# A change to a kernel

A Trainium2 kernel in raw Bass. Each change is traced through the code before it is run; then its result is given, and at the end why.

## The inputs

From the reference program:

~~~python
kernel_name = 'mk_decoder_postln_d2_seqx_r8_cc5f71'
~~~

The reference program's inputs, by name, type and shape:

~~~text
x: float32 [32, 64, 128]
ctx_1024: float32 [32, 64, 128]
mask_1x1xSxS2_bk1: bool [1, 1, 64, 64]
L0_attn_Wq: float32 [128, 128]
L0_attn_bq: float32 [128]
L0_attn_Wk: float32 [128, 128]
L0_attn_bk: float32 [128]
L0_attn_Wv: float32 [128, 128]
L0_attn_bv: float32 [128]
L0_xattn_W_Q: float32 [128, 128]
L0_xattn_W_K: float32 [128, 128]
L0_xattn_W_V: float32 [128, 128]
L0_xattn_W_O: float32 [128, 128]
L0_ffn_gate_w: float32 [64, 128]
L0_ffn_w_gate: float32 [64, 96, 128]
L0_ffn_w_up: float32 [64, 96, 128]
L0_ffn_w_down: float32 [64, 128, 96]
L1_attn_wq: float32 [128, 128]
L1_attn_bq: float32 [128]
L1_attn_wk: float32 [128, 128]
L1_attn_bk: float32 [128]
L1_attn_wv: float32 [128, 128]
L1_attn_bv: float32 [128]
L1_attn_wo: float32 [128, 128]
L1_attn_bo: float32 [128]
L1_xattn_Wq: float32 [128, 128]
L1_xattn_bq: float32 [128]
L1_xattn_Wk: float32 [128, 128]
L1_xattn_bk: float32 [128]
L1_xattn_Wv: float32 [128, 128]
L1_xattn_bv: float32 [128]
L1_xattn_Wo: float32 [128, 128]
L1_xattn_bo: float32 [128]
L1_ffn_sg: float32 [352, 128]
L1_ffn_su: float32 [352, 128]
L1_ffn_sd: float32 [128, 352]
L1_ffn_rg: float32 [7, 352, 128]
L1_ffn_ru: float32 [7, 352, 128]
L1_ffn_rd: float32 [7, 128, 352]
L1_ffn_wr: float32 [7, 128]
L1_ffn_rb: float32 [7]
~~~

## The kernel

This version passes the check below. Parts that the changes do not touch are left out, as marked.

~~~python
from contextlib import ExitStack
import numpy as np
import concourse.bass as bass
from concourse import mybir
B, T, D, H = 32, 64, 128, 16
DK = D // H
NT = B * T
P = 128
NP = NT // P
G = 4
NC = NP // G
CW = G * P
# ... lines 13 to 20 left out
R1 = 7
# ... lines 22 to 37 left out
         "iota": 16, "moe_up": 16, "moe_upb": 16, "moe_down": 16, "ffn": 2 * 16}
SLOTS = 4 * CW
NBLOCK = R1 * 4
ROW = D + 2
MORE = R1
NTILE = NC + R1 + MORE
# ... lines 44 to 49 stand in the diff
def constants():
    c = {}
    c["ident"] = np.eye(P, dtype=np.float32)
    b, t = np.arange(P) // T, np.arange(P) % T
    same = b[:, None] == b[None, :]
    ok = same & (t[:, None] <= t[None, :])
# ... lines 56 to 73 left out
    c["count_to"] = np.repeat(np.arange(MORE)[None, :], P, 0).astype(np.float32)
# ... lines 75 to 87 left out
def build(nc, d, out, upto=6):
    ctx = ExitStack()
    with ctx:
        def sb(name, shape, dt=F32):
            return ctx.enter_context(nc.sbuf_tensor(name, shape, dt))
        sems = {}
        def S(name):
            if name not in sems:
                sems[name] = ctx.enter_context(nc.semaphore(name.replace(".", "_")))
            return sems[name]
        big = [ctx.enter_context(nc.psum_tensor(f"big{i}", [P, 1024], F32)) for i in range(2)]
# ... lines 99 to 117 left out
        stats = sb("stats", [P, NP, 6])
        mv = sb("mv", [P, NP, 2])
        veps = sb("veps", [P, NP])
        rstd = sb("rstd", [P, NP])
# ... lines 122 to 125 left out
        packed = {k: sb(k, [P, sum(n for _, n in cols)]) for k, cols in PACKS.items()}
        def place(k, name):
            at = 0
            for other, n in PACKS[k]:
                if other == name:
                    return packed[k][:, at:at + n]
                at += n
# ... lines 133 to 146 left out
        negm = sb("negm", [P, NP])
# ... lines 148 to 160 left out
        def masked(*at):
            return [pv(a, HH * CW).rearrange("p (m t) -> p m t", m=HH) for a in at]
# ... lines 163 to 184 left out
        hp = [rv(8384 + i * 1024, 1024).rearrange("p (c t) -> p c t", c=2) for i in range(3)]
        h_full = [pv(8384 + i * 1024 + 512, 512) for i in range(3)]
# ... lines 187 to 190 left out
        back = [flat_v[:, i * 2 * CW:(i + 1) * 2 * CW].rearrange("p (n r h) -> p n r h", r=2, n=G) for i in range(NC)]
# ... lines 192 to 244 left out
        LB = {"x0": (None,) * 4, "lin": tuple(f"L1_attn_b{c}" for c in "qkvo"),
              "x1": tuple(f"L1_xattn_b{c}" for c in "qkvo")}
        LAG = {"x0": 2, "x1": 2, "lin": 1}
        SEQ = ["a0", "x0", "moe", "lin", "x1", "ffn"][:upto]
        LAST = SEQ[-1]
        ORD = {L: n for n, L in enumerate(i for i in SEQ if i in attn_layers)}
        XORD = {L: n for n, L in enumerate(i for i in SEQ if i in ("x0", "x1"))}
        XG = {"a0": NC, "x0": NP // 2, "moe": NC, "lin": NP // 2, "x1": NP // 2, "ffn": NC}
        LN0 = {L: sum(XG[i] for i in SEQ[:SEQ.index(L)]) for L in SEQ}
        scaled = [i for i in SEQ if XG[i] == NC or i == "x1"]
        RS0 = {L: sum(XG[i] for i in scaled[:scaled.index(L)]) for L in scaled}
# ... lines 256 to 259 left out
        def xt_wait(eng, L, ch):
            Lb = before(L)
            eng.wait_ge(S("ln.xT_ready"), LN0[Lb] + (ch + 1) * XG[Lb] // NC)
# ... lines 263 to 273 left out
        NJ = NTILE * 3
        def chunk_of(n):
            return SHARED_AT.index(n) if n in SHARED_AT else None
        def nth(n):
            return ROUTED_AT.index(n) if n in ROUTED_AT else None
# ... lines 279 to 296 left out
        slot_of = {}
        turn = {"big": 0, "one": 0}
        rotate = {"big": [0, 1], "one": [0, 1, 2, 3]}
        def take(pe, kind, job, sem, count, at=None):
            n = len(rotate[kind])
            i = rotate[kind][turn[kind] % n] if at is None else at
            turn[kind] += at is None
            if (kind, i) in reader:
                pe.wait_ge(S(reader[kind, i][0]), reader[kind, i][1])
            reader[kind, i] = (sem, count)
            slot_of[job] = (big if kind == "big" else one)[i]
            return slot_of[job]
        @block.tensor
        def _(pe):
# ... lines 311 to 313 left out
            def a0():
# ... lines 315 to 344 left out
                for ch in range(NC):
                    pe.wait_ge(S("a0.e_ready"), ch + 1)
                    o = take(pe, "one", ("a0.sum", ch), "a0.rinv", ch + 1)
                    mm(o[:, 0:G], cst["same_batch"], rsum[:, ch * G:ch * G + G], start=True, stop=True).then_inc(S("a0.sum_psum"), 1)
# ... lines 349 to 357 left out
            def xTr(L, g):
# ... lines 359 to 361 left out
                pe.wait_ge(S("ln.x_ready"), LN0[L] + g + 1)
# ... lines 363 to 365 left out
                last.then_inc(S("ln.xT_psum"), 1)
            def proj(L, c, ch, src):
                w = W[LW[L]["qk".index(c)]]
                o = take(pe, "one", (L, c, ch), f"{L}.{c}_out", ch + 1)
                mm(o[:], w, src[:, ch * CW:ch * CW + CW], start=True, stop=True).then_inc(S(f"{L}.{c}_psum"), 1)
            def vjob(L, ch, src):
                o = take(pe, "one", (L, "v", ch), "attn.v_out", NC * ORD[L] + ch + 1)
                for i in range(G):
                    for u in range(2):
                        at = batch_at(ch * G + i, u)
# ... lines 376 to 396 left out
            def attention(L):
                lin = L == "lin"
                src = xT if lin else ctxT
# ... lines 400 to 422 left out
                def scores(r):
# ... lines 424 to 432 left out
                    for half, u in tiles4:
                        at = batch_at(r, u)
# ... lines 435 to 481 left out
                for i in steps(L):
# ... lines 483 to 509 left out
                    if now:
                        pv = take(pe, "one", (L, "pv", e), "attn.o_raw", done(L, e))
# ... lines 512 to 515 left out
                    at = e if lin else i
                    if at in (2, 4):
                        queries(L, at // 2 + 1)
                    if (e + 1) % 2 == 0 and 0 <= (e + 1) // 2 < NC:
                        vjob(L, (e + 1) // 2, src)
# ... lines 521 to 528 left out
            def turn_keys(c):
                pe.wait_ge(S("moe.sel"), c + 1)
                o = take(pe, "one", ("moe.kT", c), "moe.keys", c + 1)
                for i in range(G):
                    for u in range(2):
                        r = slice(T * u, T * u + T)
# ... lines 535 to 537 left out
            def moe():
                turn_keys(NC - 1)
                pe.wait_ge(S("moe.listed"), NC)
                o = take(pe, "one", "moe.both", "moe.best", 1)
# ... lines 542 to 546 left out
                o = take(pe, "one", "moe.tok", "moe.toks", 1)
# ... lines 548 to 551 left out
                def tokens_turned(g):
                    if g == 0:
                        for half, name in enumerate(("moe.xg_first", "moe.xg0")):
                            o = take(pe, "one", ("moe.xd", 0, half), "moe.xdT", half + 1)
# ... lines 556 to 560 left out
                    o = take(pe, "one", ("moe.xd", g), "moe.xdT", g + 2)
# ... lines 562 to 565 left out
                def hidden(q):
# ... lines 567 to 570 left out
                    for g in (4 * q, 4 * q + 2):
                        pe.wait_ge(S("moe.xdT"), q + 2 if g else 1)
                        o = take(pe, "one", ("moe.h", g), "moe.h", g // 2 + 1)
# ... lines 574 to 579 left out
                def hidden_turned(g):
                    pe.wait_ge(S("moe.h"), 2 * g + 2)
                    o = take(pe, "one", ("moe.ht", g), "moe.hT", g + 1)
# ... lines 583 to 585 left out
                def lower(g):
                    if g == 0:
                        ldone("moe_down")
                    elif g == 2:
                        pe.wait_ge(S("ld_moe_down2"), 16)
                    pe.wait_ge(S("moe.hT"), g + 1)
                    o = take(pe, "one", ("moe.y", g), "moe.yf", g + 1)
# ... lines 593 to 598 left out
                def back_to_tokens(b):
# ... lines 600 to 602 left out
                    if q == 0:
                        if ch % 2 == 0:
                            take(pe, "big", ("moe.o2", ch // 2), "ln.summed", LN0["moe"] + ch + 2)
# ... lines 606 to 645 left out
            def route(c):
                pe.wait_ge(S("ffn.sofar"), c + 1)
                o = take(pe, "one", ("ffn.pos", c), "ffn.row", c + 1)
                t = slice(c * G, c * G + G)
                mm(o[:, 0:G * R1], upperb[:], selb[:, t, :].rearrange("p n e -> p (n e)"), start=True, stop=False)
                mm(o[:, 0:G * R1], onesb[:], sofar[:, t, :].rearrange("p n e -> p (n e)"), start=False, stop=True).then_inc(S("ffn.pos_psum"), 1)
            def passes(o, weights, data, start, stop):
                for i, (a_, b_) in enumerate(PASSES):
# ... lines 654 to 656 left out
            def count():
                pe.wait_ge(S("ffn.all_sofar"), 1)
                o = take(pe, "one", "ffn.count", "ffn.flag", 1)
                mm(o[:, 0:R1], onesb[:], sofar[:, NP, :], start=True, stop=True).then_inc(S("ffn.count_psum"), 1)
            def turn_in(n):
                k = nth(n)
                pe.wait_ge(S(f"ffn.xg{k % 2}"), 16 * (k // 2 + 1))
                o = take(pe, "one", ("ffn.x", n), "ffn.xs_low", n + 1, at=2)
                for i in range(G):
                    last = nc.tensor.transpose(o[:, i * P:i * P + P], xin[k % 2][:, i, 0:D], cst["ident"])
                last.then_inc(S("ffn.x_psum"), 1)
            def down(j):
                n, c = j // 3, j % 3
                k, e = CUTS[c][1], weights_of(n)
                if c == 0:
                    take(pe, "one", ("ffn.acc", n), "ffn.acc_sb", n + 1, at=n % 2)
# ... lines 673 to 679 stand in the diff
                passes(slot_of["ffn.acc", n][:], w, [hp[c][0:k, i, :] for i in range(2)], c == 0, c == 2).then_inc(S("ffn.d_psum"), 1)
            def turn_back(n):
                pe.wait_ge(S("ffn.acc_sb"), n + 1)
                o = take(pe, "one", ("ffn.yt", n), *(("ffn.shared", chunk_of(n) + 1) if n in SHARED_AT else ("ffn.y_out", nth(n) + 1)), at=3)
                for i in range(G):
                    last = nc.tensor.transpose(o[:, i * P:i * P + P], acc[:, i * P:i * P + P], cst["ident"])
                last.then_inc(S("ffn.yt_psum"), 1)
            def unit(j):
                n, c = j // 3, j % 3
                if j < NJ:
# ... lines 690 to 694 left out
                    o = take(pe, "big", ("ffn.gu", j), "ffn.gu_read", j + 1)
# ... lines 696 to 705 left out
                if c == 2 and n == NTILE - 1:
                    turn_back(n - 1)
            def ffn():
                route(NC - 1)
                for j in range(3, NJ + 2):
                    unit(j)
# ... lines 712 to 723 stand in the diff
                        last = mm(o[:, g % 2 * 512:g % 2 * 512 + 512], cst["ident"], back[g][:, :, r, :], start=False, stop=r == 1, skip_group_check=True)
                    last.then_inc(S("ffn.sum_psum"), 1)
            def context_keys(L, chunks):
                for ch in chunks:
                    proj(L, "k", ch, ctxT)
            for L in SEQ:
# ... lines 730 to 735 left out
                elif L == "moe":
                    moe()
                elif L == "ffn":
# ... lines 739 to 743 left out
        def dve_ln_a(dve, link, L, g, src, n):
            t = slice(g * n, g * n + n)
            if src is not None:
                nc.vector.tensor_tensor(s[:, t, :], src, (s if L in ("lin", "x1") else x)[:, t, :], ALU.add).then_inc(S("ln.summed"), 1)
            dve.wait_ge(S("ln.summed"), LN0[L] + g + 1)
            for i in range(n):
                last = nc.vector.bn_stats(stats[:, g * n + i, :], s[:, g * n + i, :])
            link(last)
            for i in range(n):
                last = nc.vector.bn_aggr(mv[:, g * n + i, :], stats[:, g * n + i, :])
            last.then_inc(S("ln.stats"), 1)
        def dve_ln_b(dve, L, g, n):
            dve.wait_ge(S("ln.rstd"), RS0[L] + g + 1)
            for k in range(g * n, g * n + n):
                last = nc.vector.tensor_scalar(x[:, k, :], s[:, k, :], mv[:, k, 0:1], rstd[:, k:k + 1], ALU.subtract, ALU.mult)
            last.then_inc(S("ln.x_ready"), 1)
        @block.vector
        def _(dve):
            chain = [0]
            def link(ins):
                chain[0] += 1
                ins.then_inc(S("dve_chain"), 1)
                dve.wait_ge(S("dve_chain"), chain[0])
            v = nc.vector
            def a0():
                for ch in range(NC):
                    cs = slice(ch * CW, ch * CW + CW)
                    dve.wait_ge(S("a0.k_psum"), ch + 1)
                    v.tensor_scalar(kT0[:, cs], slot_of["a0.k", ch][:], bcol["L0_attn_bk"], None, ALU.add).then_inc(S("a0.k_out"), 1)
                    dve.wait_ge(S("a0.v_psum"), ch + 1)
                    v.tensor_tensor(v0[:, cs].rearrange("p (g d) -> p g d", g=G), slot_of["a0.v", ch][:].rearrange("p (g d) -> p g d", g=G),
                                    brow["L0_attn_bv"].unsqueeze(1).to_broadcast([P, G, D]), ALU.add).then_inc(S("a0.v_out"), 1)
                for ch in range(NC):
                    cs = slice(ch * CW, ch * CW + CW)
                    dve.wait_ge(S("a0.s_psum"), ch + 1)
                    v.tensor_tensor(sm0[:, cs].rearrange("p (g d) -> p g d", g=G), slot_of["a0.s", ch][:].rearrange("p (g d) -> p g d", g=G),
                                    cst["causal_add"].unsqueeze(1).to_broadcast([P, G, P]), ALU.add).then_inc(S("a0.masked"), 1)
# ... lines 781 to 790 left out
                for ch in range(NC):
                    dve.wait_ge(S("a0.mb_psum"), ch + 1)
                    v.tensor_scalar(negm[:, ch * G:ch * G + G], slot_of["a0.mb", ch][:, 0:G], -float(D) ** -0.5, None, ALU.mult)\
                        .then_inc(S("a0.negm"), 1)
                dve.wait_ge(S("ld_x"), LOADS["x"])
                v.tensor_scalar(maskneg[:], mask8[:], NEG, None, ALU.mult).then_inc(S("maskneg"), 1)
                for ch in range(NC):
                    dve.wait_ge(S("a0.sum_psum"), ch + 1)
                    v.reciprocal(rinv[:, ch * G:ch * G + G], slot_of["a0.sum", ch][:, 0:G]).then_inc(S("a0.rinv"), 1)
                    dve.wait_ge(S("a0.o_psum"), ch + 1)
                    dve.wait_ge(S("a0.rinv"), ch + 1)
                    for i in range(G):
                        k = ch * G + i
                        last = v.scalar_tensor_tensor(out=s[:, k, :], in0=slot_of["a0.o", ch][:, i * P:i * P + P], scalar=rinv[:, k:k + 1],
                                                      in1=x[:, k, :], op0=ALU.mult, op1=ALU.add)
                    last.then_inc(S("ln.summed"), 1)
# ... lines 807 to 815 left out
            def features(ch):
                for c, dst in (("k", kl[ch % 2]), ("q", qs[:, ch % 2])):
                    dve.wait_ge(S(f"lin.{c}_out"), ch + 1)
                    v.scalar_tensor_tensor(out=dst, in0=dst, scalar=1.0, in1=rl["kq".index(c)], op0=ALU.min, op1=ALU.add)\
                        .then_inc(S(f"lin.{c}_features"), 1)
            def start_stage(L, ch):
                if L == "lin" and ch < 2:
                    features(ch)
                elif L == "moe":
# ... lines 825 to 827 left out
                elif L == "ffn":
                    choose_two(ch)
            def attention(L):
# ... lines 831 to 854 left out
                def values_in(c):
# ... lines 856 to 858 left out
                    for u in range(2):
                        r = slice(T * u, T * u + T)
                        dst = vbd[r, c % 2, :, :, u * VC:u * VC + DK]
                        src = slot_of[L, "v", c][r].rearrange("p (g h d) -> p g h d", g=G, h=H)
                        if LB[L][2] is None:
                            last = v.tensor_copy(dst, src)
                        else:
                            bias = brow[LB[L][2]][r, :].rearrange("p (h d) -> p h d", h=H).unsqueeze(1).to_broadcast([T, G, H, DK])
                            last = v.tensor_tensor(dst, src, bias, ALU.add)
# ... lines 868 to 918 left out
            def choose_experts(g):
# ... lines 920 to 931 left out
                v.tensor_tensor(ex0[:, t, :], lg[:, t, :], m8[:, t, 0:1].to_broadcast([P, G, E0]), ALU.subtract).then_inc(S("moe.less"), 1)
# ... lines 933 to 956 left out
            def choose_two(g):
# ... lines 958 to 963 left out
                v.tensor_tensor(lg1[:, :, 0:R1], slot_of["ffn", "lg", g][:, 0:G * 8].rearrange("p (g e) -> p g e", g=G)[:, :, 0:R1],
                                rbrow.unsqueeze(1).to_broadcast([P, G, R1]), ALU.add).then_inc(S("ffn.lg"), 1)
# ... lines 966 to 969 left out
                v.tensor_tensor(wn1[:, t, 0:R1], lg1[:, :, 0:R1], m81[:, :, 0:1].to_broadcast([P, G, R1]), ALU.subtract).then_inc(S("ffn.gap"), 1)
# ... lines 971 to 985 left out
            def slots(g):
                t = slice(g * G, g * G + G)
                dve.wait_ge(S("ffn.pos_psum"), g + 1)
                v.tensor_tensor(row1, slot_of["ffn.pos", g][:, 0:G * R1].rearrange("p (n e) -> p n e", e=R1),
                                cst["expert_at"].unsqueeze(1).to_broadcast([P, G, R1]), ALU.add).then_inc(S("ffn.row"), 1)
# ... lines 991 to 995 left out
                v.scalar_tensor_tensor(out=slot[:, 0, t], in0=rowsum, scalar=1.0, in1=rowmax, op0=ALU.subtract, op1=ALU.subtract)
# ... lines 997 to 999 left out
                link(v.tensor_reduce(wsum[:, t], wtwo, X, ALU.add))
# ... lines 1001 to 1003 left out
                link(v.tensor_tensor(wtwo, wtwo, wone, ALU.subtract))
                if g >= 1:
                    dve.wait_ge(S("ffn.scattered"), 16 * 2 * G * g)
                v.tensor_reduce(stage[:, :, 1, D], wone, X, ALU.add)
                v.tensor_reduce(stage[:, :, 0, D], wtwo, X, ALU.add)
                v.tensor_copy(stage[:, :, :, D + 1], cst["dest"].rearrange("p (n r) -> p n r", r=2)[:, t, :]).then_inc(S("ffn.slots"), 1)
            def share_out():
# ... lines 1011 to 1015 left out
                link(v.tensor_tensor_scan(upto_, flags, zcol[0:1].to_broadcast([1, R1 * 3]), 0.0, ALU.add, ALU.add))
                link(v.tensor_tensor(rank, upto_, flags, ALU.subtract))
                def over_all(ap):
                    return ap.unsqueeze(1).to_broadcast([1, MORE, R1 * 3])
                link(v.tensor_tensor(hit, over_all(rank), cst["count_to"][0:1].unsqueeze(2).to_broadcast([1, MORE, R1 * 3]), ALU.is_equal))
                link(v.tensor_tensor(hit, hit, over_all(flags), ALU.mult))
                for i, (name, base) in enumerate((("more_expert", 0.0), ("more_block", float(NBLOCK)))):
                    m = slice(i * MORE, i * MORE + MORE)
                    tmp = (other, hit)[i]
                    link(v.tensor_tensor(tmp, hit, over_all(cst[name][0:1]), ALU.mult))
                    link(v.tensor_reduce(found[:, m], tmp, X, ALU.add))
                    last = v.tensor_scalar(more[:, m], found[:, m], base, None, ALU.add)
                last.then_inc(S("ffn.more"), 1)
            def moe():
# ... lines 1030 to 1034 left out
                v.tensor_scalar(toks, slot_of["moe.tok"][:, 0:16], -1.0, float(NT), ALU.mult, ALU.add).then_inc(S("moe.toks"), 1)
# ... lines 1036 to 1046 left out
                def tokens_in(g):
# ... lines 1048 to 1054 left out
                    t = slice(4 * g, 4 * g + 4)
                    for n in range(4 * g, 4 * g + 4):
                        last = v.tensor_tensor(wsl4[:, n, :], xg[:, n, D + 4 * n:D + 4 * n + 4], cst["own_expert"], ALU.mult)
                    link(v.tensor_reduce(wsum[:, t], xg[:, t, D:D + E0], X, ALU.add))
                    v.tensor_reduce(wsl[:, t], wsl4[:, t, :], X, ALU.add)
# ... lines 1060 to 1066 left out
                def in_three(g):
# ... lines 1068 to 1070 left out
                    t = slice(4 * g, 4 * g + 4)
                    link(v.tensor_copy(yp[:, t, 0, :], y3))
                    link(v.tensor_tensor(r3, y3, yp[:, t, 0, :], ALU.subtract))
                    link(v.tensor_copy(yp[:, t, 1, :], r3))
                    v.tensor_tensor(yp[:, t, 2, :], r3, yp[:, t, 1, :], ALU.subtract).then_inc(S("moe.yp"), 1)
# ... lines 1076 to 1100 left out
            def split_low(k, parts=("gu", "dn")):
# ... lines 1102 to 1104 left out
                if "gu" in parts:
                    dve.wait_ge(S("ffn.w_high"), 2 * k + 1)
                    v.tensor_tensor(gur, gu, whigh[e][:, 0:2 * I1].bitcast(F32), ALU.subtract).then_inc(S("ffn.w_split"), 1)
                if "dn" in parts:
                    dve.wait_ge(S("ffn.w_high"), 2 * k + 2)
                    v.tensor_tensor(dnr, dn, whigh[e][:, 2 * I1:].bitcast(F32), ALU.subtract).then_inc(S("ffn.dn_split"), 1)
            def x_low(n):
                dve.wait_ge(S("ffn.xs_high"), n + 1)
                if n in SHARED_AT:
                    g = chunk_of(n)
                    dve.wait_ge(S("ln.xT_ready"), LN0["x1"] + 2 * g + 2)
                    v.tensor_tensor(xs[n % 2][:, 1, :], xT[:, g * CW:g * CW + CW], xs[n % 2][:, 0, :].bitcast(F32), ALU.subtract)\
                        .then_inc(S("ffn.xs_low"), 1)
                    return
                v.tensor_tensor(xs[n % 2][:, 1, :], slot_of["ffn.x", n][:], xs[n % 2][:, 0, :].bitcast(F32), ALU.subtract)\
                    .then_inc(S("ffn.xs_low"), 1)
            def slots_taken(n):
                k = nth(n)
# ... lines 1123 to 1126 left out
                else:
                    link(v.tensor_scalar(rowmax, to, 2 * NT - 0.5, float(CW), ALU.is_gt, ALU.mult))
                    v.tensor_tensor(dest[:, k, :], to, rowmax, ALU.add).then_inc(S("ffn.taken"), 1)
            def shared_in(n):
                g = chunk_of(n)
                dve.wait_ge(S("ffn.yt_psum"), n + 1)
                t = slice(g * G, g * G + G)
                v.tensor_tensor(s[:, t, :], slot_of["ffn.yt", n][:].rearrange("p (n d) -> p n d", n=G), x[:, t, :], ALU.add)\
                    .then_inc(S("ffn.shared"), 1)
            def unit(j):
# ... lines 1137 to 1141 left out
                v.tensor_tensor(h_full[c][0:k], sil[j % 2][0:k, :], slot_of["ffn.gu", j][0:k, 512:1024], ALU.mult).then_inc(S("ffn.gu_read"), 1)
                dve.wait_ge(S("ffn.gu_read"), j + 1)
                v.tensor_copy(hp[c][0:k, 0, :], h_full[c][0:k]).then_inc(S("ffn.h_high"), 1)
                if not low_by_pool(n, c):
                    dve.wait_ge(S("ffn.h_high"), j + 1)
                    v.tensor_tensor(hp[c][0:k, 1, :], h_full[c][0:k], hp[c][0:k, 0, :].bitcast(F32), ALU.subtract).then_inc(S("ffn.h_low"), 1)
# ... lines 1148 to 1162 left out
                if c == 1 and n - 2 in SHARED_AT:
                    shared_in(n - 2)
            def ffn():
                slots(NC - 1)
                for j in range(2, NJ):
                    unit(j)
# ... lines 1169 to 1189 stand in the diff
            link(v.memset(vbd[:].rearrange("p a g h c -> p (a g h c)"), 0.0))
            v.memset(vbd[0:64, :, :, :, DK:DK + 1].rearrange("p a g h c -> p (a g h) c"), 1.0)
            v.memset(vbd[64:128, :, :, :, VC + DK:VC + DK + 1].rearrange("p a g h c -> p (a g h) c"), 1.0).then_inc(S("set_up"), 1)
            dve.wait_ge(S("ld_first"), LOADS["first"])
            v.tensor_copy(identb[:], cst["ident"])
            v.tensor_copy(first_row[:], cst["first_row"])
# ... lines 1196 to 1200 left out
        def _(act):
            chain = [0]
            def link(ins):
                chain[0] += 1
                ins.then_inc(S("act_chain"), 1)
                act.wait_ge(S("act_chain"), chain[0])
            a = nc.scalar.activation
            def xT_out(L, g):
                if L == LAST:
                    return
                n = NP // XG[L]
                act.wait_ge(S("ln.xT_psum"), LN0[L] + g + 1)
                a(xT[:, g * n * P:(g + 1) * n * P], slot_of[L, "xT", g][:, 0:n * P], ACT.Copy).then_inc(S("ln.xT_ready"), 1)
            def a0():
                for ch in range(NC):
                    act.wait_ge(S("a0.q_psum"), ch + 1)
                    a(qT0[:, ch * CW:ch * CW + CW], slot_of["a0.q", ch][:], ACT.Identity, bias=bcol["L0_attn_bq"]).then_inc(S("a0.q_out"), 1)
# ... lines 1218 to 1220 left out
                for ch in range(NC):
                    act.wait_ge(S("a0.negm"), ch + 1)
                    for i in range(G):
                        k = ch * G + i
                        last = a(sm0[:, k * P:k * P + P], sm0[:, k * P:k * P + P], ACT.Exp, bias=negm[:, k:k + 1], scale=float(D) ** -0.5,
# ... lines 1226 to 1230 left out
            def keys_out(L, ch):
                act.wait_ge(S(f"{L}.k_psum"), ch + 1)
                dst, src = kT[:, ch * CW:ch * CW + CW], slot_of[L, "k", ch][:]
                if LB[L][1] is None:
                    a(dst, src, ACT.Copy).then_inc(S(f"{L}.k_out"), 1)
                else:
                    a(dst, src, ACT.Identity, bias=bcol[LB[L][1]]).then_inc(S(f"{L}.k_out"), 1)
            def queries_out(L, ch):
# ... lines 1239 to 1242 left out
                dst, src = qs[:, i, :], slot_of[L, "q", ch][:]
                if LB[L][0] is None:
                    a(dst, src, ACT.Copy).then_inc(S(f"{L}.q_out"), 1)
                else:
                    a(dst, src, ACT.Identity, bias=bcol[LB[L][0]]).then_inc(S(f"{L}.q_out"), 1)
            def features_out(ch):
                for n, (c, dst) in enumerate((("k", kl[ch % 2]), ("q", qs[:, ch % 2]))):
# ... lines 1250 to 1254 left out
                    b, src = bcol[LB["lin"][1 - n]], slot_of["lin", c, ch][:]
                    a(dst, src, ACT.Exp, bias=b)
                    a(rl[n], src, ACT.Relu, bias=b).then_inc(S(f"lin.{c}_out"), 1)
            def queries_masked(L, ch, part):
                if part == 0:
# ... lines 1260 to 1265 left out
                    elif L == "x0":
                        act.wait_ge(S("a0.s_psum" if ch == 0 else "a0.o_psum"), NC)
                    elif L == "x1":
                        act.wait_ge(S("attn.e_psum"), pairs_done("lin", G * (ch + 3) - 1))
                for m in range(4 * part, 4 * part + 4):
                    last = a(qx[L][ch % 2][:, m, :], qs[:, ch % 2, :], ACT.Copy, scale=cst["head_of"][:, m:m + 1])
                if part == 1:
                    last.then_inc(S("attn.qx"), 1)
            def start_stage(L, ch):
# ... lines 1275 to 1278 left out
                elif L in attn_layers and ch < 2:
                    queries_out(L, ch)
            def exp_logits(ch):
                t = slice(ch * G, ch * G + G)
# ... lines 1283 to 1291 left out
            def attention(L):
                lin = L == "lin"
                lag = LAG[L]
                def probs(p):
# ... lines 1296 to 1298 left out
                    a(PT[:, p % 2].rearrange("p h t -> p (h t)"), slot_of[L, "e", p][:], ACT.Exp, scale=float(DK) ** -0.5)\
                        .then_inc(S("attn.p_ready"), 1)
                for i in steps(L):
# ... lines 1302 to 1327 left out
                    if now:
# ... lines 1329 to 1331 left out
                        dst, src = oraw[:, e % 2].rearrange("p g t -> p (g t)"), slot_of[L, "pv", e][:]
                        if lin:
                            a(dst, src, ACT.Identity, bias=cst["den_eps"]).then_inc(S("attn.o_raw"), 1)
                        else:
                            a(dst, src, ACT.Copy).then_inc(S("attn.o_raw"), 1)
                    at = e if lin else i
                    if at in (2, 4):
                        if lin:
                            features_out(at // 2 + 1)
                        else:
                            queries_out(L, at // 2 + 1)
# ... lines 1343 to 1345 left out
                    elif i < NQ:
# ... lines 1347 to 1349 left out
                    if L == "x0" and "moe" in SEQ:
# ... lines 1351 to 1353 left out
                        elif e == 8:
                            exp_logits(1)
                        elif e == 9:
# ... lines 1357 to 1365 left out
            def moe():
                exp_logits(NC - 1)
                keys_in(NC - 1)
                for q in range(4):
# ... lines 1370 to 1379 left out
                    for i in range(4):
                        n = 4 * q + i
                        last = a(yf[:, i * P:i * P + P], slot_of["moe.y", q][:, i * P:i * P + P], ACT.Copy, scale=wsl[:, n:n + 1])
# ... lines 1383 to 1393 left out
            def split_high(k, parts=("gu", "dn")):
                if k < E1:
# ... lines 1396 to 1398 left out
                    elif k == 1:
# ... lines 1400 to 1410 left out
            def x_high(n):
# ... lines 1412 to 1415 left out
                if n in SHARED_AT:
                    g = chunk_of(n)
                    act.wait_ge(S("ln.xT_ready"), LN0["x1"] + 2 * g + 2)
                    src = xT[:, g * CW:g * CW + CW]
                else:
                    act.wait_ge(S("ffn.x_psum"), nth(n) + 1)
                    src = slot_of["ffn.x", n][:]
                a(xs[n % 2][:, 0, :], src, ACT.Copy).then_inc(S("ffn.xs_high"), 1)
            def gaps(g):
                act.wait_ge(S("ffn.gap"), g + 1)
                t = slice(g * G, g * G + G)
                a(wn1[:, t, 0:R1], wn1[:, t, 0:R1], ACT.Exp).then_inc(S("ffn.exp"), 1)
                act.wait_ge(S("ln.x_ready"), LN0["x1"] + 2 * g + 2)
# ... lines 1429 to 1438 left out
            def y_out(n):
                k = nth(n)
# ... lines 1441 to 1444 left out
                for i in range(G):
                    last = a(yb[k % 2][:, i, :], slot_of["ffn.yt", n][:, i * P:i * P + P], ACT.Copy, scale=wslot[:, k, i:i + 1])
                last.then_inc(S("ffn.y_out"), 1)
            def unit(j):
# ... lines 1449 to 1451 left out
                if j >= 2:
                    act.wait_ge(S("ffn.gu_read"), j - 1)
# ... lines 1454 to 1466 left out
                    acc_out(n - 1)
            def ffn():
                gaps(NC - 1)
                for j in range(2, NJ):
                    unit(j)
                acc_out(NTILE - 1)
# ... lines 1473 to 1484 stand in the diff
                    if "x0" in SEQ:
                        for ch in (0, 1):
                            keys_out("x0", ch)
                    act.wait_ge(S("ld_first"), LOADS["first"])
                    a0()
                elif L == "moe":
                    moe()
                elif L == "ffn":
# ... lines 1493 to 1496 left out
        def _(pl):
            chain = [0]
            def link(ins):
                chain[0] += 1
                ins.then_inc(S("pool_chain"), 1)
                pl.wait_ge(S("pool_chain"), chain[0])
            g_ = nc.gpsimd
# ... lines 1504 to 1509 stand in the diff
                    g_.tensor_tensor(rstd[:, t], veps[:, t], mhalf[:, t], ALU.pow).then_inc(S("ln.rstd"), 1)
                    return
                link(g_.tensor_tensor(rstd[:, t], veps[:, t], mhalf[:, t], ALU.pow))
                for k in range(g * n, g * n + n):
                    last = g_.tensor_scalar(x[:, k, :], s[:, k, :], mv[:, k, 0:1], rstd[:, k:k + 1], ALU.subtract, ALU.mult)
                last.then_inc(S("ln.x_ready"), 1)
            def keys_masked(L, ch, part):
                if part == 0:
                    pl.wait_ge(S(f"{L}.k_out"), ch + 1)
                    if ch >= 2:
                        pl.wait_ge(S("x.m_psum"), NP * XORD[L] + G * (ch - 1))
                    elif L == "x1" and ch == 1:
                        pl.wait_ge(S("attn.e_psum"), pairs_done("lin", NP - 1))
                for m in range(4 * part, 4 * part + 4):
                    last = g_.tensor_scalar(kx[L][ch % 2][:, m, :], kT[:, ch * CW:ch * CW + CW], cst["head_of"][:, m:m + 1], 1.0, ALU.mult, ALU.mult)
                if part == 1:
                    last.then_inc(S("x.kx"), 1)
            def attention(L):
                lin = L == "lin"
                for i in steps(L):
# ... lines 1530 to 1532 left out
                    if L != "x0" and 0 <= e < NQ:
                        t = slice(2 * e, 2 * e + 2)
                        Lb = before(L)
                        pl.wait_ge(S("ln.x_ready"), LN0[Lb] + XG[Lb] * e // NQ + 1)
                        bo = brow[LB[L][3]].unsqueeze(1).to_broadcast([P, 2, D])
                        g_.tensor_tensor(s[:, t, :], x[:, t, :], bo, ALU.add).then_inc(S("attn.pre"), 1)
                    if 0 <= e - 2 < NQ:
                        ln(L, e - 2)
# ... lines 1541 to 1549 left out
            def scatter(c, part):
                pl.wait_ge(S("prefill"), 16)
                pl.wait_ge(S("ffn.slots"), c + 1)
                pl.wait_ge(S("ffn.staged"), c + 1)
                for i in part:
                    n = c * G + i
                    for r in range(2):
                        g_.indirect_dma_start(out=xd, out_offset=bass.IndirectOffsetOnAxis(ap=slot[:, r, n:n + 1], axis=0),
                                              in_=stage[:, i, r, :], in_offset=None).then_inc(S("ffn.scattered"), 16)
            def ffn():
                scatter(NC - 1, range(G))
                def scatter_back(k):
                    pl.wait_ge(S("ffn.y_out"), k + 1)
                    for i in range(G):
                        g_.indirect_dma_start(out=y2, out_offset=bass.IndirectOffsetOnAxis(ap=dest[:, k, i:i + 1], axis=0),
# ... lines 1565 to 1577 stand in the diff
            g_.tensor_copy(empty.rearrange("p (i c) -> p i c", c=ROW)[:, :, D + 1], cst["dump"]).then_inc(S("empty"), 1)
            pl.wait_ge(S("set_up"), 1)
            for L in SEQ:
                if L == "a0" and "x0" in SEQ:
                    pl.wait_ge(S("ld_first"), LOADS["first"])
                    for ch in range(2):
                        for part in range(2):
                            keys_masked("x0", ch, part)
                if L == "moe":
                    pl.wait_ge(S("moe.toks"), 2)
                    pl.wait_ge(S("moe.rows"), ROWS_WRITTEN)
                    for n in range(16):
                        g_.indirect_dma_start(out=xg[:, n, :], out_offset=None, in_=xw,
                                              in_offset=bass.IndirectOffsetOnAxis(ap=toki[:, n:n + 1], axis=0)).then_inc(S(f"moe.xg{n // 4}" if n >= 2 else "moe.xg_first"), 16)
                    pl.wait_ge(S("moe.h_psum"), 8)
                    link(g_.memset(vbd[:].rearrange("p a g h c -> p (a g h c)"), 0.0))
                    link(g_.memset(vbd[0:64, :, :, :, DK:DK + 1].rearrange("p a g h c -> p (a g h) c"), 1.0))
                    g_.memset(vbd[64:128, :, :, :, VC + DK:VC + DK + 1].rearrange("p a g h c -> p (a g h) c"), 1.0).then_inc(S("vbd_again"), 1)
                    pl.wait_ge(S("vbd_again"), 1)
# ... lines 1597 to 1602 left out
                for g in range(XG[L]):
                    ln(L, g)
        @block.sync
        def _(sp):
            def load(name, dst, src):
                sp.dma_start(dst, src).then_inc(S("ld_" + name), 16)
# ... lines 1609 to 1617 left out
            load("first", packed["rows"][:], d["rows"].rearrange("(a n) -> a n", a=1).to_broadcast([P, sum(n for _, n in PACKS["rows"])]))
# ... lines 1619 to 1644 left out
            def moe():
                rows = xw.rearrange("(b n t) c -> b t n c", b=2, t=T)
                def write_rows(c0, c1):
                    sp.wait_ge(S("ln.x_ready"), LN0["x0"] + 2 * c1)
# ... lines 1649 to 1663 left out
            def ffn():
                def x_in(k, at):
# ... lines 1666 to 1668 left out
                    sp.dma_start(xin[k % 2].rearrange("p i c -> p (i c)"), at).then_inc(S(f"ffn.xg{k % 2}"), 16)
# ... lines 1670 to 1680 left out
                experts = [sp.value_load(more[0:1, k:k + 1], min_val=0, max_val=R1) for k in range(MORE)]
                blocks = [sp.value_load(more[0:1, MORE + k:MORE + k + 1], min_val=0, max_val=NBLOCK) for k in range(MORE)]
# ... lines 1683 to 1685 left out
                    x_in(e, xd_blocks[:, 4 * e, :])
                x_in(R1, xd_blocks[:, bass.ds(blocks[0], 1), :])
                for k in range(1, MORE):
                    x_in(R1 + k, xd_blocks[:, bass.ds(blocks[k], 1), :])
                    if k + 1 < MORE:
                        weights_in(k + 1, bass.ds(experts[k + 1], 1))
# ... lines 1692 to 1698 stand in the diff
                    moe()
                if L in attn_layers:
                    attention(L)
                if L == "ffn":
                    ffn()
# ... lines 1704 to 1709 stand in the diff
    return np.ascontiguousarray(a.reshape(2, NP, T, D).transpose(0, 2, 1, 3).reshape(P, NP * D))
def turned(a):
    return np.ascontiguousarray(a.reshape(2, NP, T, D).transpose(3, 1, 0, 2).reshape(D, NT))
def lay_out(inputs):
    a = {k: np.asarray(v) for k, v in inputs.items()}
    m = {"x": tiles(a["x"]), "xT": turned(a["x"]), "ctxT": turned(a["ctx_1024"])}
    for L in ("L1_attn_wo", "L1_xattn_Wo"):
# ... lines 1717 to 1749 left out
~~~

## The check

Each version is built for the chip and then run in the instruction-level simulator with its race detector on. The run must end, and the outputs must be finite and agree with the reference within bounds. A version can fail by a data race, a semaphore race, a deadlock, NaN or inf, wrong values, a read of memory that it has not written, or a refusal by the build. The simulator fills memory that was never written with NaN and refuses most reads of bytes that still belong to an earlier tile.

## Change 1, to the kernel above

~~~diff
--- before.py
+++ after.py
@@ -44,6 +44,7 @@
 SHARED_AT = (0, 1, 2, NTILE - 1)
 ROUTED_AT = [n for n in range(NTILE) if n not in SHARED_AT]
 ROWS_WRITTEN = 6 * 16
+LAST_CHUNKS = (3, 0, 2, 1)
 def token_order():
     p, b2, t = np.meshgrid(np.arange(NP), np.arange(2), np.arange(T), indexing="ij")
     return (b2 * NP * T + p * T + t).reshape(-1)
@@ -673,7 +674,7 @@
                 if c == 0:
                     pe.wait_ge(S("ffn.dn_split"), splits_for(n))
                 if low_by_pool(n, c):
-                    pe.wait_ge(S("ffn.h_pool"), nth(n) + 1)
+                    pe.wait_ge(S("ffn.by_pool"), nth(n) + 1)
                 else:
                     pe.wait_ge(S("ffn.h_low"), low_count(n, c))
                 w = [whigh[e][0:k, 2 * I1 + c * D:2 * I1 + (c + 1) * D], wlowr[e][1][0:k, c * D:(c + 1) * D]]
@@ -712,12 +713,12 @@
                     if j == 4:
                         count()
                 turn_back(NTILE - 1)
-                pe.wait_ge(S("ffn.shared"), NC)
-                for g in range(NC):
-                    o = take(pe, "big", ("ffn.sum", g), "ffn.gu_read", NJ, at=g // 2)
+                pe.wait_ge(S("ffn.shared"), 2)
+                for g in range(2):
+                    o = take(pe, "big", ("ffn.sum", g), "ffn.gu_read", NJ, at=g)
                     mm(o[:, g % 2 * 512:g % 2 * 512 + 512], cst["ident"], s[:, g * G:g * G + G, :].rearrange("p n d -> p (n d)"),
                        start=True, stop=False, skip_group_check=True)
-                for g in range(NC):
+                for g in range(2):
                     pe.wait_ge(S(f"ffn.back{g}"), 16)
                     o = slot_of["ffn.sum", g]
                     for r in range(2):
@@ -1169,21 +1170,30 @@
                 for n in (NTILE - 2, NTILE - 1):
                     if n in SHARED_AT:
                         shared_in(n)
-                def minus_mean(g):
-                    dve.wait_ge(S("ln.rstd"), RS0["ffn"] + g + 1)
+                def minus_mean(at):
+                    dve.wait_ge(S("ln.rstd"), RS0["ffn"] + at + 1)
+                    g = LAST_CHUNKS[at]
                     t = slice(g * G, g * G + G)
                     v.scalar_tensor_tensor(out=negm[:, t], in0=mv[:, t, 0], scalar=-1.0, in1=rstd[:, t], op0=ALU.mult, op1=ALU.mult)\
                         .then_inc(S("ffn.negm"), 1)
-                for g in range(NC):
-                    dve.wait_ge(S("ffn.sum_psum"), g + 1)
+                dve.wait_ge(S("ffn.back3"), 16)
+                t = slice(3 * G, 4 * G)
+                for r in range(2):
+                    link(v.tensor_tensor(s[:, t, :], s[:, t, :], back[3][:, :, r, :], ALU.add))
+                for at, g in enumerate(LAST_CHUNKS):
+                    if g < 2:
+                        dve.wait_ge(S("ffn.sum_psum"), g + 1)
+                    elif g == 2:
+                        dve.wait_ge(S("ffn.by_pool"), R1 + MORE + 2)
                     for i in range(G):
-                        last = v.bn_stats(stats[:, g * G + i, :], slot_of["ffn.sum", g][:, g % 2 * 512 + i * P:g % 2 * 512 + i * P + P])
+                        src = slot_of["ffn.sum", g][:, g % 2 * 512 + i * P:g % 2 * 512 + i * P + P] if g < 2 else s[:, g * G + i, :]
+                        last = v.bn_stats(stats[:, g * G + i, :], src)
                     link(last)
                     for i in range(G):
                         last = v.bn_aggr(mv[:, g * G + i, :], stats[:, g * G + i, :])
                     last.then_inc(S("ln.stats"), 1)
-                    if g >= 1:
-                        minus_mean(g - 1)
+                    if at >= 1:
+                        minus_mean(at - 1)
                 minus_mean(NC - 1)
             v.memset(mhalf[:], -0.5)
             v.memset(zcol[:], 0.0)
@@ -1473,12 +1483,12 @@
                 for n in (NTILE - 2, NTILE - 1):
                     if n in ROUTED_AT:
                         y_out(n)
-                for g in range(NC):
-                    act.wait_ge(S("ffn.negm"), g + 1)
+                for at, g in enumerate(LAST_CHUNKS):
+                    act.wait_ge(S("ffn.negm"), at + 1)
                     for i in range(G):
                         k = g * G + i
-                        last = a(x[:, k, :], slot_of["ffn.sum", g][:, g % 2 * 512 + i * P:g % 2 * 512 + i * P + P], ACT.Identity,
-                                 bias=negm[:, k:k + 1], scale=rstd[:, k:k + 1])
+                        src = slot_of["ffn.sum", g][:, g % 2 * 512 + i * P:g % 2 * 512 + i * P + P] if g < 2 else s[:, k, :]
+                        last = a(x[:, k, :], src, ACT.Identity, bias=negm[:, k:k + 1], scale=rstd[:, k:k + 1])
                     last.then_inc(S("ln.x_ready"), 1)
             for L in SEQ:
                 if L == "a0":
@@ -1504,6 +1514,8 @@
             def ln(L, g):
                 n = NP // XG[L]
                 t = slice(g * n, g * n + n)
+                if L == "ffn":
+                    t = slice(LAST_CHUNKS[g] * n, LAST_CHUNKS[g] * n + n)
                 pl.wait_ge(S("ln.stats"), LN0[L] + g + 1)
                 link(g_.tensor_scalar(veps[:, t], mv[:, t, 1], LN_EPS, None, ALU.add))
                 if L in RS0:
@@ -1565,13 +1577,20 @@
                                               in_=yb[k % 2][:, i, :], in_offset=None).then_inc(S(f"ffn.y_scattered{k % 2}"), 16)
                 for k, n in enumerate(ROUTED_AT):
                     pl.wait_ge(S("ffn.h_high"), 3 * n + 1)
-                    g_.tensor_tensor(hp[0][:, 1, :], h_full[0], hp[0][:, 0, :].bitcast(F32), ALU.subtract).then_inc(S("ffn.h_pool"), 1)
+                    g_.tensor_tensor(hp[0][:, 1, :], h_full[0], hp[0][:, 0, :].bitcast(F32), ALU.subtract).then_inc(S("ffn.by_pool"), 1)
                     if k >= 2:
                         scatter_back(k - 2)
                 scatter_back(R1 + MORE - 2)
                 scatter_back(R1 + MORE - 1)
-                for g in range(NC):
-                    ln("ffn", g)
+                t = slice(2 * G, 3 * G)
+                pl.wait_ge(S("ffn.shared"), NC - 1)
+                pl.wait_ge(S("ffn.back2"), 16)
+                for r in range(2):
+                    g_.tensor_tensor(s[:, t, :], s[:, t, :], back[2][:, :, r, :], ALU.add).then_inc(S("ffn.by_pool"), 1)
+                    pl.wait_ge(S("ffn.by_pool"), R1 + MORE + r + 1)
+                    ln("ffn", r)
+                for at in range(2, NC):
+                    ln("ffn", at)
             link(g_.memset(empty, 0.0))
             g_.memset(mrow[:], 0.0).then_inc(S("mrow_zero"), 1)
             pl.wait_ge(S("ld_first"), LOADS["first"])
@@ -1692,7 +1711,7 @@
                 for k in range(2):
                     sp.wait_ge(S(f"ffn.y_scattered{k}"), 16 * G * (R1 + MORE) // 2)
                 rows = y2[0:2 * NT].rearrange("(p n r) h -> p (n r h)", n=NP, r=2)
-                for g in range(NC):
+                for g in LAST_CHUNKS:
                     sp.dma_start(flat_v[:, g * 2 * CW:(g + 1) * 2 * CW], rows[:, g * 2 * CW:(g + 1) * 2 * CW]).then_inc(S(f"ffn.back{g}"), 16)
             for L in SEQ:
                 if L == "moe":
@@ -1704,6 +1723,8 @@
             n = NP // XG[LAST]
             for g in range(XG[LAST]):
                 sp.wait_ge(S("ln.x_ready"), LN0[LAST] + g + 1)
+                if LAST == "ffn":
+                    g = LAST_CHUNKS[g]
                 sp.dma_start(out[:, g * n * D:(g + 1) * n * D], x[:, g * n:(g + 1) * n, :].rearrange("p n d -> p (n d)")).then_inc(S("stored"), 16)
             sp.wait_ge(S("stored"), 16 * XG[LAST])
 def tiles(a):
~~~

### Trace

1. Hunks in order.
 - `LAST_CHUNKS = (3, 0, 2, 1)`: a new module constant.
 - PE `down`: the wait on `ffn.h_pool` becomes `ffn.by_pool`.
 - PE `ffn` tail: `ffn.shared` is awaited at 2 instead of NC = 4. Only chunks 0 and 1 are summed in PSUM, at `big[0]` and `big[1]`.
 - DVE tail: chunk 3 is summed in `s` on the Vector engine from `back[3]`. Statistics run in LAST_CHUNKS order, and chunks 2 and 3 are read from `s`.
 - ACT tail: same order, with source `s` for chunks 2 and 3.
 - Pool `ln`: slice `t` is remapped for ffn.
 - Pool `ffn`: chunk 2 is added in `s`, with counts on `ffn.by_pool`.
 - SP: `back` loads and output stores follow LAST_CHUNKS.

2. Constants. NC = 4 (NT = 2048, NP = 16, G = 4), R1 = MORE = 7 and NTILE = 18. `SHARED_AT` is (0, 1, 2, 17), so tile 17 carries chunk 3. `ROUTED_AT` is 3..16, 14 tiles, which equals R1 + MORE.

3. `ffn.by_pool` counts. The Pool loop raises it once per routed tile, to 14. The `r = 0` add raises it to 15 and Pool waits for `R1 + MORE + r + 1` = 15; the `r = 1` add raises it to 16 and Pool waits for 16. PE waits for `nth(n) + 1`, from 1 to 14, and DVE waits for 16. One engine makes all increments. The second in-place add on `s` chunk 2 follows the wait for 15, with `ln("ffn", 0)` between. The counts close.

4. Does Pool's chunk 2 add read finished data? `s` chunk 2 comes from `shared_in(2)` on DVE, the third increment of `ffn.shared`; Pool has `pl.wait_ge(S("ffn.shared"), NC - 1)`, that is 3. `back[2]` arrives with `ffn.back2` at 16. Operands are SBUF, shape [P, 4, 128], so Pool may touch them. Closed by those two waits.

5. PE sums. Chunks 0 and 1 of `s` come from the first two `ffn.shared` increments, and the wait is for 2. Chunk 0 uses columns 0..511 of `big[0]`; chunk 1 uses columns 512..1023 of `big[1]`. Both takes wait for `ffn.gu_read` at NJ = 54, the last read of the gate/up pair. The two chunks sit in different tensors, so the `start=True` of one cannot clear the other's bits, and the PE write of chunk 1 does not share a bank with the DVE read of chunk 0. `ffn.sum_psum` reaches 1 then 2, matching `g + 1` for g = 0 and 1. No fault.

6. Can the engines wait in a circle? DVE at = 0 (chunk 3) needs only `ffn.back3`. Pool does the `r = 0` add, then `ln("ffn", 0)` needs the first `ln.stats`. DVE at = 1 (chunk 0) needs `sum_psum` 1, then `minus_mean(0)` needs the first `ln.rstd`, which Pool gives. Pool's `r = 1` add follows with no DVE dependence, raising 16; `ln("ffn", 1)` needs the stats of at = 1, issued before `minus_mean(0)`. DVE at = 2 (chunk 2) gets 16, then `minus_mean(1)`. At = 3 is chunk 1, then the closing `minus_mean(3)`; Pool's `ln` for 2 and 3 follows. No cycle.

7. Index agreement. At position 0, DVE writes `mv` for 12..15, Pool's `t` is slice(12, 16), `minus_mean(0)` uses g = 3, ACT writes `x` 12..15, and SP stores g = 3. At positions 1, 2 and 3 all agree on chunks 0, 2 and 1. Rebinding `g` in the SP loop comes after the wait that uses the old value. Closed.

8. The `back` loads. All four are issued after both waits on `ffn.y_scattered`, and each has its own semaphore. Reordering changes no source or destination slice. The setup of `flat_v` is left out, but the loop has no per-chunk wait that reordering could displace.

9. Now the DVE add into chunk 3. The printed sequence is `shared_in(17)`, whose last line is `v.tensor_tensor(s[:, t, :], ... x[:, t, :], ALU.add).then_inc(S("ffn.shared"), 1)` with t = 12..15. Then come `dve.wait_ge(S("ffn.back3"), 16)` and `link(v.tensor_tensor(s[:, t, :], s[:, t, :], back[3][:, :, r, :], ALU.add))` with the same t. The second instruction reads and rewrites what the first writes. What orders the read after that write's completion?

10. Same engine and queue is not enough: the Trainium skill (VectorE: DVE Perf Modes) says the pipeline drain does not make a same-engine read-after-write safe without a semaphore, and reports a following copy seeing the tail of the written tile stale. A wait covering `ffn.shared` = 4 on DVE, one that implies it, or an explicit drain is therefore needed.

11. Does `ffn.back3` imply it? Backwards: SP issues `back3` after `ffn.y_scattered`; those come from Pool's `scatter_back(13)`, which waits for `ffn.y_out` 14; that is ACT's `y_out(16)`, reading `("ffn.yt", 16)` made by `turn_back(16)`. Tile 17 is not routed, and its `shared_in(17)` contributes nothing to this chain. `shared_in(17)` itself waits for `ffn.yt_psum` at 18, a later transpose. Nothing on the printed chain needs its result.

12. Could `take` bring it in? `turn_back(17)` registers `("ffn.shared", 4)` as the reader of `one[3]`, but a wait on it would come only with a later take of that bank; no later take of `one` is printed. The two big takes wait for `gu_read`. PE's own wait is now for 2. The former `pe.wait_ge(S("ffn.shared"), NC)` was the one that ordered chunk 3's consumer after its producer, and its replacement covers only chunks 0 and 1. Pool's wait is for 3.

13. Could `link` close it? The chain wait follows the `r = 0` add and so cannot order that add's own read; `shared_in` is not linked. The second add and the `bn_stats` are correctly linked after it. The rest of the DVE stream shows the convention: `ffn.gu_read` is awaited at j + 1 by DVE before it reads its own `h_full`, and `a0.rinv` is awaited before its use.

14. The remaining places: ACT reads `s` chunk 3 after `ffn.negm`, which follows DVE's linked adds through `ln.stats` and `ln.rstd`. `ffn.h_pool` has no remaining printed waiter.

15. Forecast. One fault is found: `shared_in(17)` and the first chunk 3 add touch `s[:, 12:16, :]` with no semaphore between them. The missing edge is present on every schedule, since no chain supplies it; even if timing makes the values right, a race detector sees unordered accesses. Waits, counts and indices elsewhere close, so a data race is the expected first failure.

Verdict before the run: it fails with a data race (chance of passing: 9 in 100).

### Result

The version failed with a data race.

~~~text
RaceCondition: Single-core race (core 0)
READ(s) without proper synchronization with prior op WRITE(s) which is DVE instruction #1026, but this READ is only synchronized with DVE instructions through #1025.
Prior Instruction I-6302 : DVE TensorTensor wait:S[ffn_yt_psum]>=18 out=[dt.float32@s_set+1536:[[2048, 128], [1, 512]]] in=[dt.float32@one3_set:[[512, 128], [1, 512]], dt.float32@x_set+1536:[[2048, 128], [1, 512]]] op=AluOpType.add  update:S[ffn_shared]++1
Current Instruction I-6304 : DVE TensorTensor wait:S[ffn_back3]>=16 out=[dt.float32@s_set+1536:[[2048, 128], [1, 512]]] in=[dt.float32@s_set+1536:[[2048, 128], [1, 512]], dt.float32@vbd_set+3072:[[4096, 128], [256, 4], [1, 128]]] op=AluOpType.add  update:S[dve_chain]++1
~~~

## Trying a fix

Steps 9 to 13 found this: I-6302, DVE #1026, is shared_in(17) writing `s` chunk 3, and I-6304 is the `r = 0` add reading it after ffn_back3 only. DVE must wait for `ffn.shared` at NC; there, chunks 0 and 1 stay free to start early.

~~~diff
--- before.py
+++ after.py
@@ -1177,4 +1177,5 @@
                     v.scalar_tensor_tensor(out=negm[:, t], in0=mv[:, t, 0], scalar=-1.0, in1=rstd[:, t], op0=ALU.mult, op1=ALU.mult)\
                         .then_inc(S("ffn.negm"), 1)
+                dve.wait_ge(S("ffn.shared"), NC)
                 dve.wait_ge(S("ffn.back3"), 16)
                 t = slice(3 * G, 4 * G)
~~~

`ffn.shared` reaches 4 only when `shared_in(17)` completes, so the read and the rewrite of chunk 3 both follow its write. That increment precedes the wait in the DVE stream, so no circle forms. The `r = 1` add is linked, and chunk 2 has its own waits for 3, 15 and 16. What remains is a second fault in left-out lines or around `ffn.by_pool`, which the first message could have hidden. Chance of passing: 88 in 100.

The patched version passed the check.

The run confirms that the added wait closes the race and that no second fault shows in the simulator; the patched version was not run on a chip. The patch cures the fault: DVE waits for its own fourth increment before it reads chunk 3. The wait holds only what DVE issues after it, until DVE's own earlier add has finished, and PE keeps its wait at 2, so every part of the change stays. The run tested the hunks together and proves none alone.

## Why change 1 failed

The deciding rule is in the message, and the Trainium skill's page "VectorE: DVE Perf Modes" agrees with it: queue order does not make a same-engine read-after-write safe. Before the change, PE consumed chunk 3 behind `pe.wait_ge(S("ffn.shared"), NC)`, which ordered its read of `s` after the write of `shared_in(17)`. Whether a chip would return stale values here is unclear: the page measured particular patterns, a tail read among them, whereas this read starts at the head of the output.

The trace in hindsight. Steps 9 to 13 decided it: the pair, the missing semaphore, and the search through `back3`, `take` and `link`. Step 5 is false in "Both takes wait for `ffn.gu_read` at NJ = 54": `take` waits on the stored reader of each tensor, registered as `j + 1`. The last two jobs, j = 52 and 53, alternate over the two tensors, so one take waits for 53 and the other for 54; NJ is only the count stored for a later take. Each still covers its own tensor's last reader. The passing run settles, for the simulator, the deadlock, `by_pool` and chunk-order doubts of steps 3, 6 and 7. Step 8 noted that the setup of `flat_v` is left out.

To carry over. When a sum moves from one engine onto the engine that produced its input, check that the consumer's former semaphore wait moves with it, or that another wait, a chain of waits or an explicit drain gives the same order, since VectorE queue order alone does not order a read after the previous write.
